# A change to a kernel

A Trainium2 kernel in raw Bass. Each change is traced through the code before it is run; then its result is given, and at the end why.

## The inputs

From the reference program:

~~~python
kernel_name = 'mk_xattn_ffn_d1_seqx_r4_0f6130'
~~~

The reference program's inputs, by name, type and shape:

~~~text
x: float32 [64, 128, 256]
ctx_768: float32 [64, 128, 192]
mask_BxS2_bk0: bool [64, 128]
L0_xattn_ln_x_g: float32 [192]
L0_xattn_ln_x_b: float32 [192]
L0_xattn_ln_l_g: float32 [256]
L0_xattn_ln_l_b: float32 [256]
L0_xattn_qn_g: float32 [64]
L0_xattn_kn_g: float32 [64]
L0_xattn_Wq: float32 [256, 256]
L0_xattn_Wkv: float32 [512, 192]
L0_xattn_Wlkv: float32 [512, 256]
L0_xattn_Wo: float32 [256, 256]
L0_xattn_bo: float32 [256]
L0_ffn_router_weight: float32 [32, 256]
L0_ffn_router_bias: float32 [32]
L0_ffn_gate_w: float32 [32, 128, 256]
L0_ffn_up_w: float32 [32, 128, 256]
L0_ffn_down_w: float32 [32, 256, 128]
L0_ffn_shared_gate_w: float32 [256, 256]
L0_ffn_shared_up_w: float32 [256, 256]
L0_ffn_shared_down_w: float32 [256, 256]
~~~

## The kernel

This version passes the check below. Parts that the changes do not touch are left out, as marked.

~~~python
import concourse.bass as bass
from concourse import mybir
from contextlib import ExitStack
P = 128
NB, D, DC = 64, 256, 192
H, DH = 4, 64
E, I, TOPK, NG = 32, 128, 4, 4
UNITS = NB // 2
T = NB * P
ROW = D + 2
TILES = (T * TOPK + E * (P - 1)) // P
SLOTS = 8
TILES = -(-TILES // SLOTS) * SLOTS
FILL = 4
NPT = -(-TILES // P)
KC = DC - P
# ... lines 17 to 21 left out
class Unit:
    def __init__(self, i, par):
        self.i, self.par = i, par
        self.n = 2 * i + par
    def __add__(self, d):
        q, r = divmod(self.par + d, 2)
        return Unit(self.i + q, r)
    def exists(self):
        return 0 <= self.n < UNITS
def ge(eng, sem, value):
    if value > 0:
        eng.wait_ge(sem, value)
def upto(value, cap):
    return min(value, cap)
def at(start, n):
    return slice(start, start + n) if isinstance(start, int) else bass.ds(start, n)
def in_order(step, n):
    for s in range(n):
        step(Unit(s // 2, s % 2))
RSQRT_STEPS = 8
N_LINKS = 4 + RSQRT_STEPS
G_LINKS, C_LINKS, R_LINKS = 8, 13, 23
K_LINKS = 1 + RSQRT_STEPS
BLANK_UNIT = 16 * 2 * TOPK // FILL
# ... lines 46 to 58 stand in the diff
        def pb(name, shape):
            return c.enter_context(nc.psum_tensor(name, shape, fp32))
        def sem(name):
            return c.enter_context(nc.semaphore(name))
        x1 = sb("x1", [P, NB, D])
        mr = sb("mr", [P, NB, 2])
        ident = sb("ident", [P, P])
        w_sg = sb("w_sg", [P, 2, 2 * P])
        w_su = sb("w_su", [P, 2, 2 * P])
        w_sd = sb("w_sd", [P, 2, D])
        arena = sb("arena", [P, E * 3 * D])
        used = [0]
        def part(*shape):
            n = 1
            for s in shape:
                n *= s
            v = arena[:, used[0]:used[0] + n]
            used[0] += n
            if len(shape) == 1:
                return v
            names = "abcd"[:len(shape)]
            return v.rearrange(f"p ({' '.join(names)}) -> p {' '.join(names)}",
                               **dict(zip(names, shape)))
        w_lat = part(2, 3 * D)
        w_ctx = part(2, 2 * D)
        w_o = part(2, D)
        c_in = part(2, 2, DC)
        x_hat = part(2, D)
        c_hat = part(2, DC)
        lnT = part(2, 2 * P)
        cT = part(2, 2 * P)
        sq = part(2, 3 * D)
        raw = part(2, 3 * D)
        nqk = part(2, 3 * D)
        qT = part(2, 2, 2, P)
        kT = part(4, 2, 2 * P)
        probs = part(2, H, 2 * P)
        probsT = part(2, 2, H * P)
# ... lines 97 to 102 stand in the diff
        w_r = part(2, E)
        n1T = part(2, 2 * P)
        wj = part(2, TOPK, E)
        pay_last = part(2, TOPK, ROW)
        early = E - -(-late // D)
        w_gu = arena[:, 0:E * 2 * D].rearrange("p (e k n) -> p e k n", e=E, k=2)
        w_dn = arena[:, E * 2 * D:E * 3 * D].rearrange("p (e n) -> p e n", e=E)
        pay = sb("pay", [P, 4, TOPK, ROW])
# ... lines 111 to 121 left out
        mv = sb("mv", [P, 6, 2])
        va, ra, nb = sb("va", [P, 18]), sb("ra", [P, 18]), sb("nb", [P, 6])
# ... lines 124 to 142 left out
        before = sb("before", [P, 2, E], bf16)
# ... lines 144 to 153 left out
        history = sb("history", [P, UNITS, E])
# ... lines 155 to 157 left out
        w4 = sb("w4", [P, 2, TOPK])
        slot = sb("slot", [P, 3, 2, TOPK], i32)
        place = sb("place", [P, 2, TOPK], i32)
        first = sb("first", [P, NPT])
# ... lines 162 to 167 stand in the diff
        ones_e = sb("ones_e", [P, E])
        dest = sb("dest", [P, DESTS, 2], i32)
        ps = [pb(f"ps{n}", [P, 512]) for n in range(5)]
        psS = pb("psS", [P, 2, 2, 2 * P])
        psO = pb("psO", [P, 512])
        consts = sem("consts")
        made = sem("made")
        shared_in = sem("shared_in")
# ... lines 176 to 187 left out
        y_full, y_done = sem("y_full"), sem("y_done")
# ... lines 189 to 192 left out
        scat = [sem("scat0"), sem("scat1")]
        dI, dK, dN, dR, dS = sem("dI"), sem("dK"), sem("dN"), sem("dR"), sem("dS")
        q3, weighed = sem("q3"), sem("weighed")
        placed = sem("placed")
# ... lines 197 to 207 stand in the diff
        flat_p = pad.rearrange("p k n -> p (k n)")
        xsT = flat_p[:, 0:2 * D].rearrange("p (b n) -> p b n", b=2)
        w_now = [flat_p[:, 2 * D:4 * D].rearrange("p (k n) -> p k n", k=2),
# ... lines 211 to 214 left out
        xs_in = [sem(f"xs_in{n}") for n in range(SLOTS)]
        dest_kept, w_ready = sem("dest_kept"), sem("w_ready")
        xst_full, xst_ev, gu_full = sem("xst_full"), sem("xst_ev"), sem("gu_full")
# ... lines 218 to 227 stand in the diff
            return (nqk[:, j, :].rearrange("p (g d) -> p g d", d=DH), raw[:, j, :].rearrange("p (g d) -> p g d", d=DH),
                    (ra[:, 6:18] if j == 0 else rq).rearrange("p (g o) -> p g o", o=1).to_broadcast([P, 12, DH]))
        def paid(u):
            return pay_last if u.n == UNITS - 1 else pay[:, 2 * u.par:2 * u.par + 2]
# ... lines 232 to 237 left out
        def rsqrt(link, y, v, g, t):
            link(nc.vector.tensor_scalar(g.bitcast(i32), v.bitcast(i32), -0.5, float(0x5f3759df), ALU.mult, ALU.add))
            link(nc.vector.tensor_tensor(t, g, g, ALU.mult))
            link(nc.vector.tensor_tensor(t, t, v, ALU.mult))
            link(nc.vector.scalar_tensor_tensor(t, t, -10.0 / 3.0, t, ALU.add, ALU.mult))
            link(nc.vector.scalar_tensor_tensor(g, t, 5.0, g, ALU.add, ALU.mult))
            link(nc.vector.scalar_tensor_tensor(t, g, -27.0 / 1024.0, g, ALU.mult, ALU.mult))
            link(nc.vector.tensor_tensor(t, t, v, ALU.mult))
            link(nc.vector.scalar_tensor_tensor(y, t, 9.0 / 16.0, g, ALU.add, ALU.mult))
        def col(v, a, b):
# ... lines 248 to 260 stand in the diff
                ge(sp, hats, u.n - 1)
                ge(sp, mask_ready, u.n - 1)
                sp.dma_start(x1[:, at(2 * u.n, 2), :],
                             x[at(2 * u.n, 2)].rearrange("j p n -> p j n")).then_inc(loaded[u.par], 16)
                sp.dma_start(c_in[:, u.par], ctx[at(2 * u.n, 2)].rearrange("j p n -> p j n"))\
                  .then_inc(loaded[u.par], 16)
                sp.dma_start(mask_u8[0:1, u.par], mask[0:1, at(2 * u.n, 2), :])\
# ... lines 268 to 282 left out
            ):
                sp.dma_start(dst, src).then_inc(consts, 16)
            load(Unit(0, 1))
            for dst, src in ((w_sg, sgate), (w_su, sup), (w_sd, sdown)):
                sp.dma_start(dst[:, :, :], src.rearrange("(k p) n -> p k n", p=P)).then_inc(shared_in, 16)
# ... lines 288 to 291 left out
            def blank_unit(u):
                ge(sp, blank[u.par], BLANK_UNIT * u.i)
                blank_pages(2 * TOPK * u.n + E, 2 * TOPK, blank[u.par])
            def step(s):
                if (s + 3).exists():
                    load(s + 3)
                if s.exists():
                    blank_unit(s)
            sp.wait_ge(made, MADE)
            load(Unit(1, 0))
            blank_pages(0, E, blank_start)
            in_order(step, UNITS + 2)
            sp.wait_ge(y_done, NB)
# ... lines 305 to 337 stand in the diff
            pool.memset(tri[:, :], 0.0).then_inc(q3, 1)
            pool.memset(ones_sq[:, :], 1.0).then_inc(made, 1)
            pool.memset(ones_row[:, :], 1.0).then_inc(made, 1)
# ... lines 341 to 348 left out
            pool.memset(pad[:, :, D + 1:ROW].bitcast(i32), NOWHERE).then_inc(made, 1)
# ... lines 350 to 354 left out
            pool.iota(place[:, :, :], pattern=[[P * TOPK, 2], [1, TOPK]], base=0,
                      channel_multiplier=TOPK).then_inc(made, 1)
# ... lines 357 to 362 left out
            def mask_bias(u):
# ... lines 364 to 367 left out
                pool.tensor_scalar(mask_row[0:1, u.par, :, 1, 0:P], mask_u8[0:1, u.par], NEG, -NEG,
                                   ALU.mult, ALU.add).then_inc(mask_ready, 1)
            def add_bias(u):
                ge(pool, hats, u.n + 1)
                xu = x1[:, at(2 * u.n, 2), :]
                pool.tensor_tensor(xu, xu, bo_b[:, :].rearrange("p (o n) -> p o n", o=1).to_broadcast([P, 2, D]),
                                   ALU.add).then_inc(biased, 1)
# ... lines 375 to 382 left out
            def weights(u):
                ge(pool, dR, R_LINKS * (u.n + 1))
                pool.tensor_tensor(paid(u)[:, :, :, D:D + 1],
                                   w4[:, :, :].rearrange("p j (k o) -> p j k o", o=1),
                                   wsum[:, :].rearrange("p (j k o) -> p j k o", k=1, o=1).to_broadcast([P, 2, TOPK, 1]),
                                   ALU.mult).then_inc(weighed, 1)
            def scatter(u):
                ge(pool, weighed, u.n + 1)
                ge(pool, rows_ready, u.n + 1)
                if u.n == 0:
                    pool.wait_ge(blank_start, 16 * E // FILL)
                ge(pool, blank[u.par], BLANK_UNIT * (u.i + 1))
                for j in range(2):
                    for k in range(TOPK):
                        pool.indirect_dma_start(
                            lists, bass.IndirectOffsetOnAxis(ap=slots(u)[:, j, k:k + 1], axis=0),
                            paid(u)[:, j, k, :], None).then_inc(scat[u.par], 16)
            def step(s):
                if (s + 2).exists():
                    add_bias(s + 2)
                if (s + -2).exists():
                    places(s + -2)
                if (s + 2).exists():
                    mask_bias(s + 2)
                if (s + -2).exists():
                    weights(s + -2)
                    scatter(s + -2)
# ... lines 410 to 414 left out
            def scatter_tile(t, n):
                pool.wait_ge(dest_kept, t + 1)
                pool.wait_ge(yy_done, t + 1)
                pool.indirect_dma_start(
                    expert_out, bass.IndirectOffsetOnAxis(ap=dest[:, t % DESTS, 1:2], axis=0),
                    yy[n], None, bounds_check=T * TOPK - 1, oob_is_err=False).then_inc(y_out[n], 16)
# ... lines 421 to 423 left out
        def _(pe):
# ... lines 425 to 440 left out
            def turn_n1(u):
                pe.wait_ge(pay_x, 2 * u.n + 2)
                pe.wait_ge(e_x, upto(u.n + 3, UNITS))
                pe.wait_ge(e_k, upto(2 * u.n + 4, NB))
                ge(pe, e_n, u.n)
                for j in range(2):
                    for k in range(2):
                        m = pe.transpose(ps[0][:, k * D + j * P:k * D + (j + 1) * P],
                                         paid(u)[:, j, 0, k * P:(k + 1) * P], ident[:, :])
                m.then_inc(t_n, 1)
# ... lines 451 to 540 left out
            def out_proj(u, j):
                b = 2 * u.n + j
                pe.wait_ge(ot_ev, b + 1)
                pe.wait_ge(pb_free, upto(2 * u.n + 4, NB))
# ... lines 545 to 547 left out
            def logits(u):
                pe.wait_ge(e_n, u.n + 1)
                ge(pe, ranks_read, u.n)
                pe.wait_ge(pc_free, upto(2 * u.n + 6, NB))
                for j in range(2):
                    for k in range(2):
                        m = pe.matmul(ps[4][:, D + j * E:D + (j + 1) * E], n1T[:, k, j * P:(j + 1) * P], w_r[:, k, :],
                                      start=k == 0, stop=k == 1)
                m.then_inc(lg_full, 1)
            def positions(u):
                pe.wait_ge(ch_done, u.n + 1)
                pe.wait_ge(lg_exp, upto(u.n + 1, UNITS))
                pe.wait_ge(pc_free, upto(2 * u.n + 8, NB))
                pe.wait_ge(before_done, u.n + 1)
                for j in range(2):
                    o = ps[4][:, D + (2 + j) * E:D + (3 + j) * E]
                    pe.matmul(o, tri[:, :], chosen[:, u.par, j, :], start=True, stop=False)
                    if j == 1:
                        pe.matmul(o, ones_sq[:, :], chosen[:, u.par, 0, :], start=False, stop=False)
                    pe.matmul(o, ones_sq[:, :], before[:, u.par, :], start=False, stop=True)
                pe.matmul(ps[4][:, D + 4 * E:D + 5 * E], ones_sq[:, :], before[:, 1 - u.par, :],
                          start=True, stop=True).then_inc(pos_full, 1)
            def step(s):
# ... lines 571 to 604 left out
                if cc.exists():
                    logits(cc)
# ... lines 607 to 616 left out
                project_v(Unit(0, 0), j)
            turn_k(Unit(0, 0), 0)
# ... lines 619 to 628 stand in the diff
                for k in range(2):
                    m = pe.transpose(ps[n % 2][:, k * P:(k + 1) * P], xs[n][:, k * P:(k + 1) * P], ident[:, :])
                m.then_inc(xst_full, 1)
            def gate_up(t, n):
# ... lines 633 to 635 left out
                for which in range(2):
                    for k in range(2):
                        m = pe.matmul(ps[2 + n % 2][:, which * P:(which + 1) * P],
# ... lines 639 to 647 stand in the diff
                  .then_inc(dn_full, 1)
            expert_regs = [pe.alloc_register(f"expert{d}") for d in range(4)]
            expert = {}
            def read_expert(t):
                reg = expert_regs[t % 4]
                pe.load(reg, tab[0:1, t:t + 1])
# ... lines 654 to 656 left out
            for t in range(TILES + 1):
                if t < TILES:
                    gate_up(t, t % SLOTS)
                    read_expert(t)
                if t + 2 < TILES:
                    turn_x(t + 2, (t + 2) % SLOTS)
# ... lines 663 to 704 stand in the diff
            def normalise(u):
                act.wait_ge(dN, N_LINKS * (u.n + 1))
                ge(act, t_x, u.n)
                for j in range(2):
                    a = act.activation(x_hat[:, j, :], x1[:, at(2 * u.n + j, 1), :].rearrange("p a n -> p (a n)"),
                                       ACT.Identity, bias=nb[:, j:j + 1], scale=ra[:, j:j + 1])
                a.then_inc(xhat, 1)
                ge(act, t_c, u.n)
                for j in range(2):
                    a = act.activation(c_hat[:, j, :], c_in[:, u.par, j, :],
                                       ACT.Identity, bias=nb[:, 2 + j:3 + j], scale=ra[:, 2 + j:3 + j])
                a.then_inc(hats, 1)
            def rows_to_scatter(u, j):
                if j == 0:
                    act.wait_ge(dN, N_LINKS * (u.n + 4))
                    if paid(u) is not pay_last:
                        ge(act, scat[u.par], 128 * u.i)
                act.activation(paid(u)[:, j, :, 0:D], x1[:, at(2 * u.n + j, 1), :].to_broadcast([P, TOPK, D]),
                               ACT.Identity, bias=nb[:, 4 + j:5 + j], scale=ra[:, 4 + j:5 + j]).then_inc(pay_x, 1)
            def inputs(u):
                act.wait_ge(t_x, u.n + 1)
                ge(act, pc_full, 2 * u.n)
                for k in range(2):
                    a = act.activation(lnT[:, k, :], ps[0][:, k * D:(k + 1) * D], ACT.Identity,
                                       bias=bl[:, k:k + 1], scale=gl[:, k:k + 1])
# ... lines 730 to 732 left out
                act.activation(cT[0:KC, 1, :], ps[1][0:KC, D:2 * D], ACT.Identity,
                               bias=bx[0:KC, 1:2], scale=gx[0:KC, 1:2]).then_inc(e_c, 1)
            def projected_q(u, j):
# ... lines 736 to 740 left out
                act.activation(raw[:, j, 0:2 * D], ps[2][:, :], ACT.Copy).then_inc(pa_free, 1)
            def projected_kv(u, j):
# ... lines 743 to 747 left out
                act.activation(vv[:, 4 * u.par + 2 * j, :, 0:DH],
                               ps[3][:, D:2 * D].rearrange("p (h d) -> p h d", d=DH), ACT.Copy).then_inc(pb_free, 1)
            def values_copy(u, j):
                b = 2 * u.n + j
                act.wait_ge(pc_full, b + 1)
                act.activation(vv[:, 4 * u.par + 2 * j + 1, :, 0:DH],
                               ps[4][:, 0:D].rearrange("p (h d) -> p h d", d=DH), ACT.Copy).then_inc(pc_free, 1)
            def exps(u, j):
# ... lines 756 to 758 left out
                for g in range(H):
                    a = act.activation(probs[:, j, g, :], psS[:, g // 2, g % 2], ACT.Exp,
                                       bias=nmax[:, j, g:g + 1])
# ... lines 762 to 769 left out
            def o_copy(u, j):
# ... lines 771 to 773 left out
                act.activation(oT, psO[:, 0:D], ACT.Copy).then_inc(ot_ev, 1)
            def n1_copy(u):
                act.wait_ge(t_n, u.n + 1)
                ge(act, lg_full, u.n)
                act.activation(n1T.rearrange("p k n -> p (k n)"), ps[0][:, :], ACT.Copy).then_inc(e_n, 1)
            def logit_exp(u):
                act.wait_ge(lg_full, u.n + 1)
                ge(act, ch_done, u.n)
                act.activation(esc[:, :, :].rearrange("p j e -> p (j e)"), ps[4][:, D:D + 2 * E], ACT.Exp,
                               scale=-1.0).then_inc(lg_exp, 1)
# ... lines 784 to 788 left out
            def q_copy(u):
                act.wait_ge(t_q, u.n + 1)
                act.activation(qT[:, u.par].rearrange("p k j n -> p (k j n)"), ps[1][:, :], ACT.Copy,
                               scale=gqk[:, 0:1]).then_inc(e_q, 1)
            def step(s):
# ... lines 794 to 841 left out
            k_copy(Unit(0, 0), 0)
            k_copy(Unit(0, 0), 1)
# ... lines 844 to 852 stand in the diff
                act.activation(xsT[:, n % 2, :], ps[n % 2][:, 0:D], ACT.Copy).then_inc(xst_ev, 1)
            def weights_copy(t, n, e):
                ge(act, gu_full, t - 1)
                act.activation(w_now[n % 2], w_gu[:, at(e, 1)].rearrange("p a k n -> p (a k) n"), ACT.Copy)\
                   .then_inc(w_ready, 1)
            def gate_silu(t, n):
                act.wait_ge(gu_full, t + 1)
                ge(act, hh_done, t - 3)
                act.activation(sg[:, n % 4, :], ps[2 + n % 2][:, 0:P], ACT.Silu).then_inc(sg_done, 1)
            expert_regs = [act.alloc_register(f"next_expert{d}") for d in range(4)]
            expert = {}
            def read_expert(t):
                reg = expert_regs[t % 4]
                act.load(reg, tab[0:1, t:t + 1])
# ... lines 867 to 872 left out
            for t in range(TILES):
                gate_silu(t, t % SLOTS)
                if t + 2 < TILES:
                    weights_copy(t + 2, (t + 2) % SLOTS, expert[t + 2])
                    rows_copy(t + 2, (t + 2) % SLOTS)
# ... lines 878 to 908 stand in the diff
            def chain(order, per_unit, u):
                n = [0]
# ... lines 911 to 917 left out
            def input_statistics(run):
                ge(dve, loaded[run.par], 48 * (run.i + 1))
                for j in range(2):
                    dve.bn_stats(stats[:, j, :], x1[:, at(2 * run.n + j, 1), :].rearrange("p a n -> p (a n)"))
                    m = dve.bn_stats(stats[:, 2 + j, :], c_in[:, run.par, j, :])
                m.then_inc(dI, 1)
            def x1_statistics(run):
# ... lines 925 to 939 left out
            def square_sums(u, j):
                b = 2 * u.n + j
                dve.wait_ge(sq_full, b + 1)
                dve.tensor_reduce(va[:, 6:18] if j == 0 else ss[:, :],
                                  sq[:, j, :].rearrange("p (g d) -> p g d", d=DH), AX, ALU.add).then_inc(ss_done, 1)
                dve.wait_ge(ss_done, b + 1)
            def norms(run):
# ... lines 947 to 950 left out
                if new:
                    dve.tensor_scalar(va[:, 0:2], mv[:, 0:2, 1], 1.0 + LN_EPS, LN_EPS * LN_EPS, ALU.mult, ALU.add)
                lo, hi = 2 if new else 4, 6 if old else 4
                if hi > lo:
                    m = dve.tensor_scalar(va[:, lo:hi], mv[:, lo:hi, 1], LN_EPS, None, ALU.add)
                if heads.exists():
                    square_sums(heads, 0)
                    v = va[:, 6:18]
                    m = dve.tensor_scalar(v, v, 1.0 / DH, RMS_EPS * RMS_EPS, ALU.mult, ALU.max)
# ... lines 960 to 962 left out
                ge(dve, hats, upto(run.n, UNITS))
                ge(dve, pay_x, 2 * (run.n - 3))
# ... lines 965 to 971 stand in the diff
            def scale_first(u):
                dve.wait_ge(pb_free, 2 * u.n + 1)
                ge(dve, t_q, u.n)
                dve.tensor_tensor(*scaling(0), ALU.mult).then_inc(scaled[0], 1)
            def maxima(u, j):
# ... lines 977 to 979 left out
                dve.tensor_reduce(nmax[:, j, :], psS[:, :, :, :].rearrange("p r k n -> p (r k) n"), AX, ALU.max,
                                  negate=True).then_inc(m_done, 1)
            def normalise_o(u, j):
# ... lines 983 to 988 left out
                dve.tensor_tensor(o_n.rearrange("p (k r d) -> p r k d", k=2, r=2),
                                  o[:, :, 0:DH].rearrange("p (r k) d -> p r k d", k=2),
                                  rden[:, :].rearrange("p (r k o) -> p r k o", k=2, o=1).to_broadcast([P, 2, 2, DH]),
                                  ALU.mult).then_inc(on_done, 1)
            def residual(u, j):
# ... lines 994 to 996 left out
                xb = x1[:, at(b, 1), :].rearrange("p a n -> p (a n)")
                dve.tensor_tensor(xb, xb, ps[2 + j][:, 0:D], ALU.add).then_inc(y_done, 1)
            def scale_second(u):
# ... lines 1000 to 1006 left out
                dve.tensor_tensor(*scaling(1), ALU.mult).then_inc(scaled[1], 1)
            def top_scores(u):
                link, n = chain(dR, R_LINKS, u)
                dve.wait_ge(lg_exp, u.n + 1)
                link(dve.tensor_scalar(esc[:, :, :], esc[:, :, :], 1.0, None, ALU.add))
                link(dve.reciprocal(sc[:, :, :], esc[:, :, :]))
                link(dve.tensor_tensor(sfc[:, :, :], sc[:, :, :], rb_b[:, :, :].to_broadcast([P, 2, E]), ALU.add))
                for j in range(2):
                    for g in range(NG):
                        m = dve.max(g8[:, j, g, :], sfc[:, j, 8 * g:8 * g + 8])
                link(m)
            def best_groups(u):
                link, n = chain(dR, R_LINKS, u)
                n[0] = G_LINKS // 2
                link(dve.tensor_tensor(gs[:, :, 0:NG], g8[:, :, :, 0], g8[:, :, :, 1], ALU.add))
                for j in range(2):
                    m = dve.max(m8[:, j, :], gs[:, j, :])
                link(m)
                for j in range(2):
                    m = dve.match_replace(gr[:, j, :], m8[:, j, :], gs[:, j, :], -BIG)
                link(m)
                link(dve.tensor_tensor(gm[:, :, :], gr[:, :, 0:NG], gs[:, :, 0:NG], ALU.not_equal))
            def best_experts(u):
                link, n = chain(dR, R_LINKS, u)
                n[0] = G_LINKS
                for j in range(2):
                    m = dve.tensor_tensor(t36[:, j, 0:E].rearrange("p (g e) -> p g e", g=NG),
                                          sfc[:, j, :].rearrange("p (g e) -> p g e", g=NG),
                                          gm[:, j, :].rearrange("p (g o) -> p g o", o=1).to_broadcast([P, NG, E // NG]),
                                          ALU.mult)
                link(m)
                for j in range(2):
                    m = dve.max(n8[:, j, :], t36[:, j, :])
                link(m)
                for j in range(2):
                    m = dve.match_replace(r36[:, j, :], n8[:, j, :], t36[:, j, :], -BIG)
                link(m)
            def choose_experts(u):
                link, n = chain(dR, R_LINKS, u)
                n[0] = G_LINKS + 3
                ge(dve, pos_full, u.n)
                link(dve.tensor_tensor(chosen[:, u.par], r36[:, :, 0:E], t36[:, :, 0:E], ALU.not_equal))
                dve.tensor_tensor(before[:, 1 - u.par, :], before[:, u.par, :], chosen[:, u.par, 0, :], ALU.add)\
                   .then_inc(ch_done, 1)
                link(dve.tensor_tensor(wts[:, :, :], chosen[:, u.par], sc[:, :, :], ALU.mult))
                dve.tensor_tensor(before[:, 1 - u.par, :], before[:, 1 - u.par, :], chosen[:, u.par, 1, :], ALU.add)\
                   .then_inc(before_done, 1)
                assert n[0] == C_LINKS, n[0]
            def read_ranks(u):
                dve.wait_ge(pos_full, u.n + 1)
                rank = ps[4][:, D + 2 * E:D + 4 * E].rearrange("p (j e) -> p j e", j=2)
                both = [P, 2, E]
                dve.tensor_tensor(later[:, :, :], rank, kept[:, :, :].to_broadcast(both), ALU.is_ge)
                dve.scalar_tensor_tensor(code[:, :, :], rank, 1.0, off[:, :, :].to_broadcast(both), ALU.add, ALU.add)
                dve.tensor_scalar(need_i[:, :], ps[4][:, D + 4 * E:D + 5 * E], float(P - 1), None, ALU.add)\
                   .then_inc(ranks_read, 1)
            def assign(u):
# ... lines 1064 to 1092 left out
                dve.tensor_scalar(slots(u), c8[:, :, 0:TOPK], -1.0, None, ALU.add).then_inc(rows_ready, 1)
                assert n[0] == R_LINKS, n[0]
            def step(s):
# ... lines 1096 to 1132 left out
            x1_statistics(Unit(0, 0))
            norms(Unit(0, 0))
            dve.wait_ge(consts, 16 * CONSTS)
            dve.tensor_tensor(gqk[:, 0:1], gqk[:, 1:2], gqk[:, 2:3], ALU.mult).then_inc(gains, 1)
            dve.wait_ge(gains, 1)
            dve.tensor_scalar(gqk[:, 0:1], gqk[:, 0:1], SCALE, None, ALU.mult).then_inc(gains, 1)
            dve.wait_ge(gains, 2)
            input_statistics(Unit(0, 1))
            x1_statistics(Unit(0, 1))
            norms(Unit(0, 1))
# ... lines 1143 to 1149 stand in the diff
                m.then_inc(dB, 1)
# ... lines 1151 to 1163 stand in the diff
                ge(dve, y_out[n], left(t))
                dve.tensor_scalar(yy[n], dbank[n % 2][:, 0:D], dest[:, t % DESTS, 0:1].bitcast(fp32), None, ALU.mult)\
                   .then_inc(yy_done, 1)
            def keep_dest(t, n):
                dve.wait_ge(xs_in[n], arrived(t))
                ge(dve, y_out[n], left(t - (DESTS - SLOTS)))
                dve.tensor_copy(dest[:, t % DESTS, :], xs[n][:, D:ROW].bitcast(i32)).then_inc(dest_kept, 1)
            for t in range(4):
                keep_dest(t, t)
            for t in range(TILES + 1):
                if t < TILES:
                    hidden(t, t % SLOTS)
                if t + 4 < TILES:
# ... lines 1177 to 1224 stand in the diff
           L0_ffn_shared_gate_w, L0_ffn_shared_up_w, L0_ffn_shared_down_w):
    import numpy as np
    import concourse.bacc as bacc
# ... lines 1228 to 1230 left out
    arrays = dict(
        x=x, ctx=ctx_768, mask=np.asarray(mask_BxS2_bk0).reshape(1, NB, P),
# ... lines 1233 to 1238 left out
        down=np.asarray(L0_ffn_down_w).transpose(2, 0, 1),
# ... lines 1240 to 1250 left out
~~~

## The check

Each version is built for the chip and then run in the instruction-level simulator with its race detector on. The run must end, and the outputs must be finite and agree with the reference within bounds. A version can fail by a data race, a semaphore race, a deadlock, NaN or inf, wrong values, a read of memory that it has not written, or a refusal by the build. The simulator fills memory that was never written with NaN and refuses most reads of bytes that still belong to an earlier tile.

## Change 1, to the kernel above

~~~diff
--- before.py
+++ after.py
@@ -46,13 +46,15 @@
 CONSTS = 20
 MADE = 17
 DESTS = 16
+EARLY = 9
+IN_ARENA = 4
+ER_DEPTH = 4
 def build(nc, x, ctx, mask, ln_x_g, ln_x_b, ln_l_g, ln_l_b, qn_g, kn_g, wq, wkv, wlkv, wo, bo,
           rw, rb, gate, up, down, sgate, sup, sdown, out):
     fp32, bf16, i32, u8 = mybir.dt.float32, mybir.dt.bfloat16, mybir.dt.int32, mybir.dt.uint8
     ALU, ACT, AX = mybir.AluOpType, mybir.ActivationFunctionType, mybir.AxisListType.X
     lists = nc.dram_tensor("lists", [TILES * P, ROW], fp32).ap()
     expert_out = nc.dram_tensor("expert_out", [T * TOPK, D], fp32).ap()
-    tile_table = nc.dram_tensor("tile_table", [NPT * P], i32).ap()
     with ExitStack() as c:
         def sb(name, shape, dt=fp32):
             return c.enter_context(nc.sbuf_tensor(name, shape, dt))
@@ -97,6 +99,7 @@
         o_n = part(D)
         oT = part(D)
         vv = part(4 * 2, H, DH + 1)
+        spare = used[0]
         late = 2 * E + 2 * 2 * P + 2 * TOPK * E + 2 * TOPK * ROW
         assert used[0] <= E * 3 * D - late
         used[0] = E * 3 * D - late
@@ -162,6 +165,7 @@
         page_e = sb("page_e", [P, NPT])
         page_i = sb("page_i", [P, NPT], i32)
         tab_pc = sb("tab_pc", [P, NPT], i32)
+        tab_f = sb("tab_f", [P, NPT])
         tab = sb("tab", [1, NPT * P], i32)
         hist_j = sb("hist_j", [P, UNITS * E], bf16)
         pad = sb("pad", [P, FILL, ROW])
@@ -197,11 +201,11 @@
         biased = sem("biased")
         ranks_read = sem("ranks_read")
         table_made = sem("table_made")
-        table_out, table_in = sem("table_out"), sem("table_in")
+        table_row, table_in = sem("table_row"), sem("table_in")
         dB = sem("dB")
         blank = [sem("blank0"), sem("blank1")]
         blank_start = sem("blank_start")
-        weights_e = sem("weights_e")
+        weights_e, weights_l = sem("weights_e"), sem("weights_l")
         rows = pay.rearrange("p a k n -> p (a k) n")
         xs = [rows[:, n, :] for n in range(SLOTS)]
         yy = [rows[:, SLOTS + n, 0:D] for n in range(SLOTS)]
@@ -218,10 +222,11 @@
         sg_done, hh_done = sem("sg_done"), sem("hh_done")
         dn_full, yy_done = sem("dn_full"), sem("yy_done")
         y_out = [sem(f"y_out{n}") for n in range(SLOTS)]
-        er_in = [sem("er_in0"), sem("er_in1")]
+        er_in = [sem(f"er_in{n}") for n in range(ER_DEPTH)]
         nh, nt_full, nt_ev = sem("nh"), sem("nt_full"), sem("nt_ev")
         sgu_full, ssg_done, sh_done = sem("sgu_full"), sem("ssg_done"), sem("sh_done")
-        sd_full, dC, dD, res_done = sem("sd_full"), sem("dC"), sem("dD"), sem("res_done")
+        sd_full, sx_done = sem("sd_full"), sem("sx_done")
+        dC, dD, res_done = sem("dC"), sem("dD"), sem("res_done")
         stored = [sem("stored0"), sem("stored1")]
         block = c.enter_context(nc.Block())
         def scaling(j):
@@ -248,13 +253,23 @@
             return v[a:b].rearrange("(p o) -> p o", o=1)
         def wide(v):
             return v.rearrange("(a n) -> a n", a=1).to_broadcast([P, v.shape[0]])
-        er = arena[:, 0:2 * 2 * TOPK * D].rearrange("p (a j k n) -> p a j k n", a=2, j=2, k=TOPK)
-        used[0] = 2 * 2 * TOPK * D
-        n1h = part(2, 2, D)
-        ncT = part(2, 2, D)
-        shs, shh = part(2, 2, D), part(2, 2, D)
+        er = arena[:, 0:ER_DEPTH * 2 * TOPK * D].rearrange("p (a j k n) -> p a j k n", a=ER_DEPTH, j=2, k=TOPK)
+        used[0] = ER_DEPTH * 2 * TOPK * D
         esum, e2 = part(2, D), part(2, 2, D)
         res = part(2, 2, D)
+        late_set = [part(2 * D) for _ in range(4)]
+        early_set = [arena[:, spare + n * 2 * D:spare + (n + 1) * 2 * D] for n in range(3)] + [flat_p[:, 0:2 * D]]
+        flat_y = pay[:, 2:4].rearrange("p a k n -> p (a k n)")
+        mid_set = [flat_y[:, n * 2 * D:(n + 1) * 2 * D] for n in range(4)]
+        assert spare + 3 * 2 * D <= E * 3 * D - late
+        def shared_set(u):
+            return early_set if u < IN_ARENA else mid_set if u < EARLY else late_set
+        def n1_of(u):
+            return shared_set(u)[0].rearrange("p (j n) -> p j n", j=2)
+        def n1T_of(u):
+            return shared_set(u)[1].rearrange("p (k n) -> p k n", k=2)
+        def gated(u):
+            return shared_set(u)[2 + u % 2].rearrange("p (m n) -> p m n", m=2)
         @block.sync
         def _(sp):
             def load(u):
@@ -305,33 +320,40 @@
             for k in range(2):
                 for which, w in ((0, gate), (1, up)):
                     sp.dma_start(w_gu[:, :, k, which * I:(which + 1) * I], w[:, k]).then_inc(weights_e, 16)
+            sp.wait_ge(sx_done, 2 * IN_ARENA)
             sp.dma_start(w_dn[:, 0:early], down[:, 0:early]).then_inc(weights_e, 16)
-            sp.wait_ge(table_made, 1)
-            sp.dma_start(tile_table.rearrange("(c p) -> p c", p=P), tab_pc[:, :]).then_inc(table_out, 16)
-            sp.wait_ge(table_out, 16)
-            sp.dma_start(tab[0:1, :], tile_table.rearrange("(a n) -> a n", a=1)).then_inc(table_in, 16)
-            sp.wait_ge(table_in, 16)
             sp.wait_ge(scat[0], 16 * 8 * UNITS // 2)
             sp.wait_ge(scat[1], 16 * 8 * UNITS // 2)
             for par in range(2):
                 sp.wait_ge(blank[par], BLANK_UNIT * UNITS // 2)
             sp.wait_ge(rows_ready, UNITS)
-            sp.dma_start(w_dn[:, early:E], down[:, early:E]).then_inc(weights_e, 16)
             def load_tile(t, n):
                 ge(sp, xst_full, t - SLOTS + 1)
                 ge(sp, dest_kept, t - SLOTS + 1)
                 sp.dma_start(xs[n], lists[at(t * P, P), :]).then_inc(xs_in[n], 16)
             for t in range(TILES):
                 load_tile(t, t % SLOTS)
+                if t == 1:
+                    sp.dma_start(w_dn[:, early:E], down[:, early:E]).then_inc(weights_l, 16)
             for n in range(SLOTS):
                 sp.wait_ge(y_out[n], 16 * (TILES // SLOTS))
             sp.wait_ge(dn_full, TILES)
             er_d = expert_out.rearrange("(b p k) n -> p b k n", p=P, k=TOPK)
-            def load_er(u):
-                ge(sp, dC, u.n - 1)
-                sp.dma_start(er[:, u.par], er_d[:, at(2 * u.n, 2)]).then_inc(er_in[u.par], 16)
-            for s in range(UNITS):
-                load_er(Unit(s // 2, s % 2))
+            out_d = out.rearrange("b p n -> p b n")
+            def load_er(v):
+                ge(sp, dC, v - ER_DEPTH + 1)
+                sp.dma_start(er[:, v % ER_DEPTH], er_d[:, at(2 * v, 2)]).then_inc(er_in[v % ER_DEPTH], 16)
+            def store(v):
+                sp.wait_ge(res_done, v + 1)
+                sp.dma_start(out_d[:, at(2 * v, 2), :], res[:, v % 2]).then_inc(stored[v % 2], 16)
+            for v in range(ER_DEPTH):
+                load_er(v)
+            for v in range(UNITS):
+                if v + ER_DEPTH < UNITS:
+                    load_er(v + ER_DEPTH)
+                store(v)
+            for m in stored:
+                sp.wait_ge(m, 16 * UNITS // 2)
         @block.gpsimd
         def _(pool):
             pool.memset(ident[:, :], 0.0).then_inc(q3, 1)
@@ -619,10 +641,66 @@
             turn_k(Unit(0, 0), 1)
             turn_q(Unit(0, 0))
             turn_inputs(Unit(0, 1))
-            in_order(step, UNITS + 2)
+            in_order(step, UNITS)
+            dbank = [psS[:, 0].rearrange("p a n -> p (a n)"), psS[:, 1].rearrange("p a n -> p (a n)")]
+            def shared_turn(u):
+                pe.wait_ge(nh, u + 1)
+                ge(pe, nt_ev, u)
+                for j in range(2):
+                    for k in range(2):
+                        m = pe.transpose(psO[:, k * D + j * P:k * D + (j + 1) * P],
+                                         n1_of(u)[:, j, k * P:(k + 1) * P], ident[:, :])
+                m.then_inc(nt_full, 1)
+            def shared_up(u, mm):
+                pe.wait_ge(nt_ev, u + 1)
+                ge(pe, sh_done, 2 * u - 1 + mm)
+                for which, w in ((0, w_sg), (1, w_su)):
+                    for k in range(2):
+                        m = pe.matmul(ps[2 + mm][:, which * D:(which + 1) * D], w[:, k, mm * P:(mm + 1) * P],
+                                      n1T_of(u)[:, k, :], start=k == 0, stop=k == 1)
+                m.then_inc(sgu_full, 1)
+            def shared_down(u):
+                pe.wait_ge(sh_done, 2 * u + 2)
+                for j in range(2):
+                    ge(pe, sx_done, 2 * u + j - 1)
+                    for mm in range(2):
+                        m = pe.matmul(dbank[j][:, 0:D], gated(u)[:, mm, j * P:(j + 1) * P], w_sd[:, mm, :],
+                                      start=mm == 0, stop=mm == 1)
+                    m.then_inc(sd_full, 1)
+            def table_as_row():
+                pe.wait_ge(table_made, 1)
+                for q in range(NPT):
+                    m = pe.matmul(ps[4][0:1, q * P:(q + 1) * P], tab_f[:, q:q + 1], ident[:, :], start=True, stop=True)
+                m.then_inc(table_row, 1)
+            last = Unit(UNITS // 2 - 1, 1)
+            pe.wait_ge(shared_in, 16 * 3)
+            pe.wait_ge(y_done, NB - 1)
+            shared_turn(0)
+            for u in range(EARLY + 1):
+                if u < EARLY:
+                    shared_up(u, 0)
+                if u + 1 < EARLY:
+                    shared_turn(u + 1)
+                if u == 0:
+                    pe.wait_ge(y_done, NB)
+                if u < EARLY:
+                    shared_up(u, 1)
+                if u == 0:
+                    turn_n1(last)
+                if u == 1:
+                    positions(last + -1)
+                    logits(last)
+                if u == 3:
+                    positions(last)
+                if u == EARLY:
+                    table_as_row()
+                if u >= 1:
+                    shared_down(u - 1)
             pe.wait_ge(rows_ready, UNITS)
-            pe.wait_ge(table_in, 16)
-            pe.wait_ge(weights_e, 16 * 6)
+            pe.wait_ge(sh_done, 2 * EARLY)
+            pe.wait_ge(sx_done, 2 * EARLY)
+            pe.wait_ge(table_in, 1)
+            pe.wait_ge(weights_e, 16 * 5)
             def turn_x(t, n):
                 pe.wait_ge(xs_in[n], arrived(t))
                 ge(pe, xst_ev, t - 1)
@@ -639,9 +717,10 @@
                                       w_now[n % 2][:, k, which * I:(which + 1) * I],
                                       xsT[:, n % 2, k * P:(k + 1) * P], start=k == 0, stop=k == 1)
                 m.then_inc(gu_full, 1)
-            dbank = [psS[:, 0].rearrange("p a n -> p (a n)"), psS[:, 1].rearrange("p a n -> p (a n)")]
             def down_proj(t, n, e):
                 pe.wait_ge(hh_done, t + 1)
+                if t == 0:
+                    pe.wait_ge(weights_l, 16)
                 ge(pe, yy_done, t - 1)
                 pe.matmul(dbank[n % 2][:, 0:D], hh[:, n % 4, :],
                           w_dn[:, at(e, 1), :].rearrange("p a n -> p (a n)"), start=True, stop=True)\
@@ -663,42 +742,16 @@
                 if t >= 1:
                     down_proj(t - 1, (t - 1) % SLOTS, expert[t - 1])
             pe.wait_ge(yy_done, TILES)
-            pe.wait_ge(shared_in, 16 * 3)
-            def shared_turn(u):
-                pe.wait_ge(nh, u.n + 1)
-                ge(pe, nt_ev, u.n)
-                for j in range(2):
-                    for k in range(2):
-                        m = pe.transpose(ps[0][:, k * D + j * P:k * D + (j + 1) * P],
-                                         n1h[:, u.par, j, k * P:(k + 1) * P], ident[:, :])
-                m.then_inc(nt_full, 1)
-            def shared_up(u, mm):
-                pe.wait_ge(nt_ev, u.n + 1)
-                ge(pe, sh_done, 2 * u.n - 1 + mm)
-                for which, w in ((0, w_sg), (1, w_su)):
-                    for k in range(2):
-                        m = pe.matmul(ps[1 + 2 * mm + which][:, 0:D], w[:, k, mm * P:(mm + 1) * P],
-                                      ncT[:, u.par, k, :], start=k == 0, stop=k == 1)
-                m.then_inc(sgu_full, 1)
-            def shared_down(u):
-                pe.wait_ge(sh_done, 2 * u.n + 2)
-                for j in range(2):
-                    ge(pe, res_done, 2 * u.n + j - 1)
-                    for mm in range(2):
-                        m = pe.matmul(dbank[j][:, 0:D], shh[:, u.par, mm, j * P:(j + 1) * P], w_sd[:, mm, :],
-                                      start=mm == 0, stop=mm == 1)
-                    m.then_inc(sd_full, 1)
-            def step(s):
-                if s.exists():
-                    shared_up(s, 0)
-                if (s + -1).exists():
-                    shared_down(s + -1)
-                if (s + 1).exists():
-                    shared_turn(s + 1)
-                if s.exists():
-                    shared_up(s, 1)
-            shared_turn(Unit(0, 0))
-            in_order(step, UNITS + 1)
+            shared_turn(EARLY)
+            for u in range(EARLY, UNITS + 1):
+                if u < UNITS:
+                    shared_up(u, 0)
+                if u + 1 < UNITS:
+                    shared_turn(u + 1)
+                if u < UNITS:
+                    shared_up(u, 1)
+                if u >= EARLY + 1:
+                    shared_down(u - 1)
         @block.scalar
         def _(act):
             act.wait_ge(made, MADE)
@@ -844,9 +897,47 @@
             act.wait_ge(gains, 2)
             q_copy(Unit(0, 0))
             inputs(Unit(0, 1))
-            in_order(step, UNITS + 2)
-            act.wait_ge(table_in, 16)
-            act.wait_ge(weights_e, 16 * 6)
+            in_order(step, UNITS)
+            def norm_again(u):
+                ge(act, nt_full, u)
+                for j in range(2):
+                    b = 2 * u + j
+                    a = act.activation(n1_of(u)[:, j, :], x1[:, b, :], ACT.Identity,
+                                       bias=mr[:, b, 0:1], scale=mr[:, b, 1:2])
+                a.then_inc(nh, 1)
+            def turned(u):
+                act.wait_ge(nt_full, u + 1)
+                ge(act, sgu_full, 2 * u)
+                act.activation(shared_set(u)[1], psO[:, :], ACT.Copy).then_inc(nt_ev, 1)
+            def shared_silu(u, mm):
+                act.wait_ge(sgu_full, 2 * u + mm + 1)
+                ge(act, sd_full, 2 * (u - 1))
+                act.activation(gated(u)[:, mm, :], ps[2 + mm][:, 0:D], ACT.Silu).then_inc(ssg_done, 1)
+            last = Unit(UNITS // 2 - 1, 1)
+            norm_again(0)
+            turned(0)
+            for u in range(EARLY):
+                if u + 1 < EARLY:
+                    if u + 1 == IN_ARENA:
+                        act.wait_ge(scat[1], 128 * (UNITS // 2 - 1))
+                    norm_again(u + 1)
+                shared_silu(u, 0)
+                if u + 1 < EARLY:
+                    turned(u + 1)
+                if u == 1:
+                    act.wait_ge(blank_start, 16 * E // FILL)
+                    for par in range(2):
+                        act.wait_ge(blank[par], BLANK_UNIT * UNITS // 2)
+                shared_silu(u, 1)
+                if u == 0:
+                    rows_to_scatter(last, 0)
+                    rows_to_scatter(last, 1)
+                    n1_copy(last)
+                if u == 1:
+                    logit_exp(last)
+            act.wait_ge(table_in, 1)
+            act.wait_ge(weights_e, 16 * 5)
+            act.wait_ge(sd_full, 2 * EARLY)
             def rows_copy(t, n):
                 act.wait_ge(xst_full, t + 1)
                 ge(act, gu_full, t - 1)
@@ -878,31 +969,15 @@
                 if t + 4 < TILES:
                     read_expert(t + 4)
             act.wait_ge(dn_full, TILES)
-            out_d = out.rearrange("b p n -> p b n")
-            def turned(u):
-                act.wait_ge(nt_full, u.n + 1)
-                ge(act, sgu_full, 2 * (u.n - 1))
-                act.activation(ncT[:, u.par].rearrange("p k n -> p (k n)"), ps[0][:, :], ACT.Copy).then_inc(nt_ev, 1)
-            def shared_silu(u, mm):
-                act.wait_ge(sgu_full, 2 * u.n + mm + 1)
-                ge(act, sh_done, 2 * (u.n - 2) + mm + 1)
-                act.activation(shs[:, u.par, mm, :], ps[1 + 2 * mm][:, 0:D], ACT.Silu).then_inc(ssg_done, 1)
-            def store(u):
-                act.wait_ge(res_done, 2 * u.n + 2)
-                act.dma_start(out_d[:, at(2 * u.n, 2), :], res[:, u.par]).then_inc(stored[u.par], 16)
-            def step(s):
-                if s.exists():
-                    shared_silu(s, 0)
-                if (s + 1).exists():
-                    turned(s + 1)
-                if s.exists():
-                    shared_silu(s, 1)
-                if (s + -1).exists():
-                    store(s + -1)
-            turned(Unit(0, 0))
-            in_order(step, UNITS + 1)
-            for s in stored:
-                act.wait_ge(s, 16 * UNITS // 2)
+            norm_again(EARLY)
+            turned(EARLY)
+            for u in range(EARLY, UNITS):
+                if u + 1 < UNITS:
+                    norm_again(u + 1)
+                shared_silu(u, 0)
+                if u + 1 < UNITS:
+                    turned(u + 1)
+                shared_silu(u, 1)
         @block.vector
         def _(dve):
             dve.wait_ge(made, MADE)
@@ -965,7 +1040,7 @@
                 rsqrt(link, ra[:, lo:top], va[:, lo:top], ry[:, lo:top], rt[:, lo:top])
                 if old:
                     u = run + -3
-                    dve.tensor_copy(mr[:, at(2 * u.n, 2), 0:1], mv[:, 4:6, 0:1])
+                    dve.scalar_tensor_tensor(mr[:, at(2 * u.n, 2), 0], mv[:, 4:6, 0], -1.0, ra[:, 4:6], ALU.mult, ALU.mult)
                     dve.tensor_copy(mr[:, at(2 * u.n, 2), 1:2], ra[:, 4:6].rearrange("p (j o) -> p j o", o=1))
                 link(dve.scalar_tensor_tensor(nb[:, lo:hi], mv[:, lo:hi, 0], -1.0, ra[:, lo:hi], ALU.mult, ALU.mult))
                 assert n[0] == N_LINKS
@@ -1143,7 +1218,43 @@
             scale_first(Unit(0, 0))
             square_sums(Unit(0, 0), 1)
             scale_second(Unit(0, 0))
-            in_order(step, UNITS + 2)
+            in_order(step, UNITS)
+            def shared_hidden(u, mm):
+                dve.wait_ge(ssg_done, 2 * u + mm + 1)
+                g = gated(u)[:, mm, :]
+                dve.tensor_tensor(g, g, ps[2 + mm][:, D:2 * D], ALU.mult).then_inc(sh_done, 1)
+            dbank = [psS[:, 0].rearrange("p a n -> p (a n)"), psS[:, 1].rearrange("p a n -> p (a n)")]
+            def add_shared(u):
+                for j in range(2):
+                    dve.wait_ge(sd_full, 2 * u + j + 1)
+                    xb = x1[:, 2 * u + j, :]
+                    dve.tensor_tensor(xb, xb, dbank[j][:, 0:D], ALU.add).then_inc(sx_done, 1)
+            def shared_step(u):
+                shared_hidden(u, 0)
+                shared_hidden(u, 1)
+                if u >= 1:
+                    add_shared(u - 1)
+            last = Unit(UNITS // 2 - 1, 1)
+            x1_statistics(last + 3)
+            norms(last + 3)
+            shared_hidden(0, 0)
+            top_scores(last + -1)
+            best_groups(last + -1)
+            shared_hidden(0, 1)
+            best_experts(last + -1)
+            choose_experts(last + -1)
+            shared_step(1)
+            read_ranks(last + -1)
+            assign(last + -1)
+            shared_step(2)
+            top_scores(last)
+            best_groups(last)
+            best_experts(last)
+            choose_experts(last)
+            shared_step(3)
+            read_ranks(last)
+            assign(last)
+            shared_step(4)
             for q in range(NPT):
                 m = dve.tensor_scalar(hist_j[:, :], history[:, :, :].rearrange("p u e -> p (u e)"), first[:, q:q + 1],
                                       0.0, ALU.is_le, ALU.add, accum_out=page_e[:, q:q + 1])
@@ -1151,13 +1262,19 @@
                 dve.wait_ge(dB, q + 1)
             dve.tensor_copy(page_i[:, :], page_e[:, :]).then_inc(dB, 1)
             dve.wait_ge(dB, NPT + 1)
-            dve.tensor_scalar(tab_pc[:, :], page_i[:, :], E - 1, None, ALU.bitwise_and).then_inc(table_made, 1)
+            dve.tensor_scalar(tab_pc[:, :], page_i[:, :], E - 1, None, ALU.bitwise_and).then_inc(dB, 1)
+            dve.wait_ge(dB, NPT + 2)
+            dve.tensor_copy(tab_f[:, :], tab_pc[:, :]).then_inc(table_made, 1)
+            for u in range(5, EARLY):
+                shared_step(u)
+            dve.wait_ge(table_row, 1)
+            dve.tensor_copy(tab[0:1, :], ps[4][0:1, 0:NPT * P]).then_inc(table_in, 1)
+            add_shared(EARLY - 1)
             def hidden(t, n):
                 dve.wait_ge(sg_done, t + 1)
                 ge(dve, dn_full, t - 3)
                 dve.tensor_tensor(hh[:, n % 4, :], sg[:, n % 4, :], ps[2 + n % 2][:, P:2 * P], ALU.mult)\
                    .then_inc(hh_done, 1)
-            dbank = [psS[:, 0].rearrange("p a n -> p (a n)"), psS[:, 1].rearrange("p a n -> p (a n)")]
             def weigh_result(t, n):
                 dve.wait_ge(dn_full, t + 1)
                 dve.wait_ge(dest_kept, t + 1)
@@ -1177,48 +1294,27 @@
                     keep_dest(t + 4, (t + 4) % SLOTS)
                 if t >= 1:
                     weigh_result(t - 1, (t - 1) % SLOTS)
-            def norm_again(u):
-                ge(dve, nt_full, u.n - 1)
-                for j in range(2):
-                    b = at(2 * u.n + j, 1)
-                    m = dve.tensor_scalar(n1h[:, u.par, j, :], x1[:, b, :].rearrange("p a n -> p (a n)"),
-                                          mr[:, b, 0:1].rearrange("p a n -> p (a n)"),
-                                          mr[:, b, 1:2].rearrange("p a n -> p (a n)"), ALU.subtract, ALU.mult)
-                m.then_inc(nh, 1)
-            def shared_hidden(u, mm):
-                dve.wait_ge(ssg_done, 2 * u.n + mm + 1)
-                ge(dve, sd_full, 2 * (u.n - 1))
-                dve.tensor_tensor(shh[:, u.par, mm, :], shs[:, u.par, mm, :], ps[2 + 2 * mm][:, 0:D], ALU.mult)\
-                   .then_inc(sh_done, 1)
-            def sum_rows(u):
-                dve.wait_ge(er_in[u.par], 16 * (u.i + 1))
-                dve.tensor_tensor(e2, er[:, u.par, :, 0:2, :], er[:, u.par, :, 2:4, :], ALU.add).then_inc(dC, 1)
-                dve.wait_ge(dC, u.n + 1)
+            def sum_rows(v):
+                dve.wait_ge(er_in[v % ER_DEPTH], 16 * (v // ER_DEPTH + 1))
+                four = er[:, v % ER_DEPTH]
+                dve.tensor_tensor(e2, four[:, :, 0:2, :], four[:, :, 2:4, :], ALU.add).then_inc(dC, 1)
+                dve.wait_ge(dC, v + 1)
                 dve.tensor_tensor(esum, e2[:, :, 0, :], e2[:, :, 1, :], ALU.add).then_inc(dD, 1)
-                dve.wait_ge(dD, 2 * u.n + 1)
-                ge(dve, stored[u.par], 16 * u.i)
-                dve.tensor_tensor(res[:, u.par], esum, x1[:, at(2 * u.n, 2), :], ALU.add).then_inc(dD, 1)
-                dve.wait_ge(dD, 2 * u.n + 2)
-            def add_shared(u):
-                for j in range(2):
-                    dve.wait_ge(sd_full, 2 * u.n + j + 1)
-                    dve.tensor_tensor(res[:, u.par, j, :], res[:, u.par, j, :], dbank[j][:, 0:D], ALU.add)\
-                       .then_inc(res_done, 1)
-            def step(s):
-                if s.exists():
-                    shared_hidden(s, 0)
-                if (s + -1).exists():
-                    sum_rows(s + -1)
-                if s.exists():
-                    shared_hidden(s, 1)
-                if (s + -1).exists():
-                    add_shared(s + -1)
-                if (s + 2).exists():
-                    norm_again(s + 2)
-            dve.wait_ge(dn_full, TILES)
-            norm_again(Unit(0, 0))
-            norm_again(Unit(0, 1))
-            in_order(step, UNITS + 1)
+                dve.wait_ge(dD, v + 1)
+                dve.wait_ge(sx_done, 2 * v + 2)
+                ge(dve, stored[v % 2], 16 * (v // 2))
+                dve.tensor_tensor(res[:, v % 2], esum, x1[:, at(2 * v, 2), :], ALU.add).then_inc(res_done, 1)
+            summed = 0
+            for u in range(EARLY, UNITS + 1):
+                if u < UNITS:
+                    shared_hidden(u, 0)
+                    shared_hidden(u, 1)
+                if u > EARLY:
+                    add_shared(u - 1)
+                while summed < min(u, (u - EARLY + 1) * UNITS // (UNITS - EARLY + 1)):
+                    sum_rows(summed)
+                    summed += 1
+            assert summed == UNITS
 def kernel(x, ctx_768, mask_BxS2_bk0, L0_xattn_ln_x_g, L0_xattn_ln_x_b, L0_xattn_ln_l_g, L0_xattn_ln_l_b,
            L0_xattn_qn_g, L0_xattn_kn_g, L0_xattn_Wq, L0_xattn_Wkv, L0_xattn_Wlkv, L0_xattn_Wo, L0_xattn_bo,
            L0_ffn_router_weight, L0_ffn_router_bias, L0_ffn_gate_w, L0_ffn_up_w, L0_ffn_down_w,
~~~

### Trace

1. The diff, in order.
- Constants: EARLY = 9, IN_ARENA = 4, ER_DEPTH = 4. The DRAM tensor `tile_table` is gone.
- Memory: `spare = used[0]`, new `tab_f`. New views `late_set`, `early_set` (arena from `spare`, and `flat_p`), `mid_set` (`pay[:, 2:4]`), and a four-deep `er`.
- Semaphores: `table_row`, `weights_l`, `sx_done`, four `er_in`.
- SP: waits `sx_done` 8 before `w_dn[:, 0:early]`, moves the late `w_dn` after tile 1, loads `er`, and stores the result.
- PE: steps cut to UNITS. The tail interleaves shared FFN units 0..8 with `turn_n1`, `positions` and `logits`. `table_as_row` uses `ps[4]`, `shared_turn` uses `psO`, ups use `ps[2]`/`ps[3]`, downs use `psS`.
- ACT: same cut; `norm_again`, `turned`, `shared_silu`, with the router tail at u = 0 and 1.
- DVE: same cut; the router tail between `shared_step` calls, the table, then `sum_rows` after the experts. `mr` now holds the bias, -mean * rstd.

2. Space of the early set. Parts up to `vv`: weights 3072, `c_in` 768, `x_hat` 512, `c_hat` 384, `lnT` and `cT` 1024, `sq`/`raw`/`nqk` 4608, `qT` 1024, `kT` 2048, `probs` and `probsT` 4096, `o_n` and `oT` 512, `vv` 2080. The sum is 20128 floats. The late block is 64 + 512 + 256 + 2064 = 2896, and 24576 - 2896 = 21680. Three slots end at 20128 + 1536 = 21664, so the assert holds. `w_gu` ends at 16384, below `spare`. `early` is 32 - 12 = 20, so the early `w_dn` spans 16384..21504 and meets the slots; `sp.wait_ge(sx_done, 2 * IN_ARENA)` puts it after `add_shared(3)`. The late `w_dn` follows in SP program order. Closed.

3. Does `mid_set` overwrite pay rows still being scattered? Odd units 1..29 use `pay[:, 2:4]`, and unit 31 uses `pay_last`. Fifteen odd units give 15 * 128 = 1920 on `scat[1]`, and ACT waits `128 * (UNITS // 2 - 1)` = 1920 before `norm_again(4)`. Four slots take 2048 of 2064 floats. `yy` uses the same rows later, after DVE has passed `sd_full` 18 in `add_shared(8)`. Closed.

4. Which units remain for the tails? `last` is Unit(15, 1), n = 31; `last + -1` has divmod(0, 2) = (0, 0), so n = 30. The PE tail calls `turn_n1(31)`, `positions(30)`, `logits(31)`, `positions(31)`. The DVE tail calls `norms(34)`, all router stages of 30, then those of 31. The step bodies are left out, but `pos_full` for unit 30 can come only from the tail's `positions(30)`, so `read_ranks(30)` cannot have run earlier.

5. Trip u = 0. PE: `shared_up(0, 0)`, `shared_turn(1)`, wait y_done 64, `shared_up(0, 1)`, `turn_n1(31)`, which wants `pay_x` 64. ACT gives that in `rows_to_scatter(31, ...)` after `shared_silu(0, 1)`, itself needing only `sgu_full` 2. It also needs `dN` of `norms(34)`, which DVE issues first in its tail. `n1_copy(31)` then gives `e_n` 32. DVE runs `shared_hidden(0, 0)`, top scores of 30, `shared_hidden(0, 1)`, choice of 30. No cycle here.

6. Trip u = 1 on PE, in code order: `shared_up(1, 0)`, `shared_turn(2)`, `shared_up(1, 1)`, `positions(30)`, `logits(31)`, and only then `shared_down(0)`. `positions(30)` wants `ch_done` 31 and `before_done` 31, which `choose_experts(30)` gives, so `pos_full` reaches 31.

7. Can `logits(31)` start? Its lines include `pe.wait_ge(e_n, u.n + 1)`, satisfied at 32, and `ge(pe, ranks_read, u.n)`, which is `ranks_read` >= 31. The printed increment is one per `read_ranks`, so units 0..30 must all have read. Units 0..29 give 30; the 31st is `read_ranks(30)`.

8. Where is `read_ranks(30)` on DVE? The order is `choose_experts(last + -1)`, `shared_step(1)`, `read_ranks(last + -1)`. `shared_step(1)` runs `shared_hidden(1, 0)` and `(1, 1)`. These can finish: ACT's `shared_silu(1, ...)` waits `sgu_full` 3 and 4, both issued by PE before `positions(30)`, and `ge(act, sd_full, 0)` is no wait. Next comes `if u >= 1: add_shared(u - 1)`, so `add_shared(0)` waits `sd_full` >= 1.

9. Who raises `sd_full` from 0? Only `shared_down`. Its first call is `shared_down(0)`, in PE trip u = 1, behind `logits(31)`. So PE holds at `ranks_read` >= 31 with the value 30, and DVE holds at `sd_full` >= 1 with the value 0, each behind the other in program order. ACT then stops in `logit_exp(31)` at `lg_full` 32. A wait blocks its own engine's stream, so no schedule escapes. The cycle closes on printed lines alone.

10. A second place: does ACT overwrite `pad` too early? `gated(1)` is `shared_set(1)[3]` = `flat_p[:, 0:2 * D]`, which lies in `pad`. `shared_silu(1, 0)` writes its first 256 floats before the `blank_start` and `blank[par]` waits, which stand in front of `shared_silu(1, 1)`. If `pad` is the source of the blanking DMAs, as the waits suggest, the blanks of units 30 and 31 have no printed order before that write. The Trainium skill's page on DMA says only the full completion count shows that a transfer is over. The body of `blank_pages` is left out, so this race is likely but not shown. It would be met slightly before the stall.

11. The table row. `table_as_row` multiplies `tab_f[:, q:q + 1]` by `ident` into `ps[4][0:1, q * P:...]`. The table has (32768 + 4064) / 128 = 287 tiles, rounded up to 288, so NPT = 3 and 384 columns fit one 2 KiB bank. `table_made` orders `tab_f`, `table_row` orders the DVE copy, and `read_ranks(31)` precedes both. Closed.

12. The sign of `mr`. `norm_again` computes scale * x + bias, with bias = -mean * rstd from the new `scalar_tensor_tensor` and scale = `ra`. That matches (x - mean) * rstd. Closed.

13. The end. `er_in[v % 4]` waits 16 * (v // 4 + 1), and each reload waits `dC` v - 3, the first reader of that slot. `res` is guarded by `stored`, and the last store waits for UNITS increments of `res_done`, one per `sum_rows`. Closed, though never reached.

14. Weighing. The PE/DVE cycle between `logits(31)`, `read_ranks(30)`, `add_shared(0)` and `shared_down(0)` is certain on every schedule. The `pad` overwrite is the rival and depends on a source line not printed. The forecast is that the kernel hangs in the shared tail at u = 1.

Verdict before the run: it deadlocks (chance of passing: 3 in 100).

### Result

The version failed with a data race.

~~~text
RaceCondition: Single-core race (core 0)
WRITE(pad) without proper synchronization with prior op READ(pad) that updates blank0 to 512, but this WRITE only waited on blank0 >= 480. The prior op is SDMA packets on HWDGE queue of SP (qSPDynamicHW) engines 0,1,2,3,4,5,6,7,8,9,10,11,12,13,14,15 (#188 on engine 0).
Prior Instruction I-330 :  SP DMACopy out=[dt.float32@lists_set+9114624:[[258, 128], [33024, 4], [1, 258]]] in=[dt.float32@pad_set:[[1032, 128], [258, 4], [1, 258]]] queue=qSPDynamicHW mode=Copy oob_is_err=True cce_op=AluOpType.bypass single_packet=False ant_dge_precooked=True  update:S[blank0]+=16
Current Instruction I-19704 : ACT Activation wait:S[sgu_full]>=3 out=[dt.float32@pad_set:[[1032, 128], [1, 256]]] in=[dt.float32@ps2_set:[[512, 128], [1, 256]], 0, 1, 0] func=ActivationFunctionType.Silu  update:S[ssg_done]++1
~~~

## Trying a fix

Step 10 found it: I-19704, `shared_silu(1, 0)`, writes `pad` knowing blank0 >= 480, while I-330's read completes at 512. The `blank` waits must precede that write. Steps 7 to 9 hold too: `logits(last)` must follow `shared_down(0)`, or `ranks_read` stays at 30.

~~~diff
--- before.py
+++ after.py
@@ -690,5 +690,4 @@
                 if u == 1:
                     positions(last + -1)
-                    logits(last)
                 if u == 3:
                     positions(last)
@@ -697,4 +696,6 @@
                 if u >= 1:
                     shared_down(u - 1)
+                if u == 1:
+                    logits(last)
             pe.wait_ge(rows_ready, UNITS)
             pe.wait_ge(sh_done, 2 * EARLY)
@@ -922,11 +923,11 @@
                         act.wait_ge(scat[1], 128 * (UNITS // 2 - 1))
                     norm_again(u + 1)
-                shared_silu(u, 0)
-                if u + 1 < EARLY:
-                    turned(u + 1)
                 if u == 1:
                     act.wait_ge(blank_start, 16 * E // FILL)
                     for par in range(2):
                         act.wait_ge(blank[par], BLANK_UNIT * UNITS // 2)
+                shared_silu(u, 0)
+                if u + 1 < EARLY:
+                    turned(u + 1)
                 shared_silu(u, 1)
                 if u == 0:
~~~

Each `blank[par]` reaches 32 * 16 = 512 and `blank_start` 128, so both halves of `gated(1)` follow every blanking read. `shared_down(0)` needs only `sh_done` 2; it frees `add_shared(0)`, `read_ranks(30)` and then `logits(31)`. `logit_exp(31)` and `positions(31)` still come later, so no new cycle appears. The risk is an order in left-out lines, or another race in the reused `arena` and `pay`; neither shows in the printed waits. Chance of passing: 80 in 100.

The patched version passed the check.

The run confirms that the patched version, not run on a chip, has no fault left that the check finds. The patch cures the overwrite; it also orders `turned(2)`, which does not touch `pad`, behind the last blanking. "must follow `shared_down(0)`" is too strong: `read_ranks(last + -1)` before `shared_step(1)` would also break the cycle. That hunk was not tested alone, so the run does not prove it.

## Why change 1 failed

The rule comes from the checker's message and the Trainium skill's DMA page: a DMA's full completion count shows that the transfer is over, its read of the source included; a smaller count does not. Before the change, SP waited for both `blank` counts before `load_tile`, and `rows_copy` came behind those loads through `xst_full`.

A chip has the same unordered access. The harm to outputs is unclear: this write covers columns 0..255 of the first filler row and leaves `NOWHERE` in column 257, so damaged blank rows would probably still be discarded (not run).

The trace in hindsight. Step 10 found the pair, the early write and the late waits, but called the race "likely but not shown" because the body of `blank_pages` is left out. Printed lines already pointed to `pad` as the source: its shape is `[P, FILL, ROW]`, `BLANK_UNIT` divides by `FILL`, and Pool puts `NOWHERE` into its last column.

Step 14 went wrong: it ranked the stall first although step 10 itself said the overwrite "would be met slightly before the stall". `shared_silu(1, 0)` needs only `sgu_full` 3, which PE raises before `positions(last + -1)` and `logits(last)`. The checker needs only a missing order, not a bad schedule.

The cycle of steps 7 to 9 holds on the printed code, though no run reached it. The patched version lacks it, because `logits(last)` now comes after `shared_down(0)`. The message names only `blank0`, hence unit 30; it neither shows nor clears unit 31, which step 10 also named.

To carry over. When a change reuses a DMA's source buffer as scratch, check that the writer's first write, not only its second, is ordered after the DMA's full completion count, by its own wait or through another engine's. When two faults are found, rank them by which instruction comes first, counting a missing order as certain under a race detector.
